# A change to a kernel

A Trainium2 kernel in Tile. Each change is traced through the code before it is run; then its result is given, and at the end why.

## The kernel

This version passes the check below.

~~~python
from contextlib import ExitStack
import concourse.bass as bass
import concourse.tile as tile
from concourse import mybir
from concourse.masks import make_identity
from concourse._compat import with_exitstack
F32 = mybir.dt.float32
F32R = mybir.dt.float32r
BF16 = mybir.dt.bfloat16
U16 = mybir.dt.uint16
I32 = mybir.dt.int32
AF = mybir.ActivationFunctionType
ALU = mybir.AluOpType
AX = mybir.AxisListType
P = 128
HALF = 512
EPS = 1e-5
@with_exitstack
def general_path(
    ctx: ExitStack,
    tc: tile.TileContext,
    x: bass.AP,
    adj: bass.AP,
    nodemask: bass.AP,
    g_weight: bass.AP,
    g_w_ih: bass.AP,
    g_w_hh: bass.AP,
    g_b_ih: bass.AP,
    g_b_hh: bass.AP,
    c_w: bass.AP,
    c_b: bass.AP,
    c_gamma: bass.AP,
    c_beta: bass.AP,
    out: bass.AP,
):
    nc = tc.nc
    B, N, C = x.shape
    L = g_weight.shape[0]
    NB = N // P
    NH = N // HALF
    BH = HALF // P
    assert C == P
    const = ctx.enter_context(tc.tile_pool(name="const", bufs=1))
    adjp = ctx.enter_context(tc.tile_pool(name="adjp", bufs=10))
    work = ctx.enter_context(tc.tile_pool(name="work", bufs=2))
    small = ctx.enter_context(tc.tile_pool(name="small", bufs=2))
    dram = ctx.enter_context(tc.tile_pool(name="dram", bufs=1, space=bass.MemoryType.DRAM))
    ps_m = ctx.enter_context(tc.tile_pool(name="ps_m", bufs=1, space=bass.MemoryType.PSUM))
    ps_t = ctx.enter_context(tc.tile_pool(name="ps_t", bufs=2, space=bass.MemoryType.PSUM))
    def acc(tag, name):
        return ps_m.tile([P, HALF], F32, tag=tag, name=name)
    def tmp(name):
        return ps_t.tile([P, HALF], F32, tag="tmp", name=name)
    adjT_d = [dram.tile([N, N], F32, tag=f"adjT{b}", name=f"adjT_d{b}") for b in range(B)]
    xmid_d = [dram.tile([N, C], F32, tag=f"xmid{b}", name=f"xmid_d{b}") for b in range(B)]
    def load_x(b):
        xt = work.tile([P, NB, C], F32, tag="x", name=f"x{b}")
        nc.sync.dma_start(xt, x[b].rearrange("(k p) c -> p k c", p=P))
        return xt
    def load_rows(src, name):
        ts = []
        for j in range(NB):
            t = adjp.tile([P, N], F32, tag="adj", name=f"{name}_{j}")
            nc.sync.dma_start(t, src[j * P : (j + 1) * P, :])
            ts.append(t)
        return ts
    ident = const.tile([P, P], F32, tag="ident", name="ident")
    make_identity(nc, ident)
    eps_t = const.tile([P, 1], F32, tag="eps", name="eps_t")
    nc.vector.memset(eps_t, EPS)
    x0 = load_x(0)
    w_g = const.tile([P, L, C], F32, tag="w_g", name="w_g")
    nc.sync.dma_start(w_g, g_weight.rearrange("l c d -> c l d"))
    w_c = const.tile([P, L, C], F32, tag="w_c", name="w_c")
    w_ihT = const.tile([P, L, 3 * C], F32, tag="w_ihT", name="w_ihT")
    w_hhT = const.tile([P, L, 3 * C], F32, tag="w_hhT", name="w_hhT")
    maskT = const.tile([P, B * NB], F32, tag="maskT", name="maskT")
    NV = 2 * 3 * L + 3 * L
    vecs = const.tile([P, NV], F32, tag="vecs", name="vecs")
    brz = const.tile([P, 3 * L], F32, tag="brz", name="brz")
    with tc.tile_pool(name="prep", bufs=2) as prep:
        for src, dst in ((g_w_hh, w_hhT), (g_w_ih, w_ihT)):
            for i in range(L):
                wn = prep.tile([P, 3, C], F32, tag="wn", name="wn")
                nc.scalar.dma_start(wn, src[i].rearrange("(g p) c -> p g c", p=P))
                pt = tmp("pt_w")
                for g in range(3):
                    nc.tensor.transpose(pt[:, g * P : (g + 1) * P], wn[:, g, :], ident)
                nc.vector.tensor_copy(dst[:, i, :], pt[:, : 3 * P])
        vn = prep.tile([NV, C], F32, tag="vn", name="vn")
        r0 = 0
        for src in (g_b_ih, g_b_hh):
            nc.scalar.dma_start(vn[r0 : r0 + 3 * L, :], src.rearrange("l (g c) -> (l g) c", c=C))
            r0 += 3 * L
        for src in (c_b, c_gamma, c_beta):
            nc.scalar.dma_start(vn[r0 : r0 + L, :], src)
            r0 += L
        pt = tmp("pt_v")
        nc.tensor.transpose(pt[:, :NV], vn, ident[:NV, :NV])
        nc.vector.tensor_copy(vecs, pt[:, :NV])
        nc.vector.tensor_add(brz, vecs[:, : 3 * L], vecs[:, 3 * L : 6 * L])
        mn = prep.tile([P, P], F32, tag="mn", name="mn")
        nc.scalar.dma_start(mn, nodemask.rearrange("b (k p) -> (b k) p", p=P))
        pt = tmp("pt_m")
        nc.tensor.transpose(pt[:, :P], mn, ident)
        nc.vector.tensor_copy(maskT, pt[:, : B * NB])
    nc.scalar.dma_start(w_c, c_w.rearrange("l c d -> c l d"))
    def b_in(i):
        return vecs[:, 3 * i + 2 : 3 * i + 3]
    def b_hn(i):
        return vecs[:, 3 * L + 3 * i + 2 : 3 * L + 3 * i + 3]
    def cvec(kind, i):
        o = 6 * L + kind * L + i
        return vecs[:, o : o + 1]
    feat_pool = ctx.enter_context(tc.tile_pool(name="feat", bufs=1))
    feat = [feat_pool.tile([P, N], F32, tag=f"f{b}", name=f"feat{b}") for b in range(B)]
    def norm_transposed(xt, name):
        stats = small.tile([P, NB, 6], F32, tag="ln_st", name=f"st_{name}")
        mv = small.tile([P, NB, 2], F32, tag="ln_mv", name=f"mv_{name}")
        for k in range(NB):
            nc.vector.bn_stats(stats[:, k, :], xt[:, k, :])
            nc.vector.bn_aggr(mv[:, k, :], stats[:, k, :])
        rs = small.tile([P, NB], F32, tag="ln_rs", name=f"rs_{name}")
        nc.scalar.activation(rs, mv[:, :, 1], AF.Sqrt, bias=eps_t)
        nc.vector.reciprocal(rs, rs)
        y = work.tile([P, NB, C], F32, tag="y", name=f"y_{name}", bufs=1)
        hT = work.tile([P, N], F32, tag="h", name=f"h_{name}", bufs=4)
        for hf in range(NH):
            pt = tmp(f"pt_{name}_{hf}")
            for q in range(BH):
                k = hf * BH + q
                nc.vector.tensor_scalar(
                    y[:, k, :], xt[:, k, :], mv[:, k, 0:1], rs[:, k : k + 1], ALU.subtract, ALU.mult
                )
                nc.tensor.transpose(pt[:, q * P : (q + 1) * P], y[:, k, :], ident)
            nc.scalar.activation(hT[:, hf * HALF : (hf + 1) * HALF], pt, AF.Relu)
        return hT
    def features_times(w, hT, hw, g, name):
        pt = tmp(f"hw_{name}_{g}")
        for q in range(BH):
            j = g * BH + q
            nc.tensor.matmul(pt[:, q * P : (q + 1) * P], hT[:, j * P : (j + 1) * P], w, start=True, stop=True)
        nc.vector.tensor_copy(hw[:, g * HALF : (g + 1) * HALF], pt)
    def aggregate(pm, hw, rows, g):
        for q in range(BH):
            j = g * BH + q
            for hf in range(NH):
                nc.tensor.matmul(
                    pm[hf],
                    hw[:, j * P : (j + 1) * P],
                    rows[j][:, hf * HALF : (hf + 1) * HALF],
                    start=(j == 0),
                    stop=(j == NB - 1),
                )
    def transpose_rows(b, rows, m):
        t = work.tile([P, N], F32, tag="adjT", name=f"adjT{b}_{m}", bufs=NB)
        for hf in range(NH):
            pt = tmp(f"pt_adj{b}_{m}_{hf}")
            for q in range(BH):
                nc.tensor.transpose(
                    pt[:, q * P : (q + 1) * P], rows[hf * BH + q][:, m * P : (m + 1) * P], ident
                )
            nc.scalar.copy(t[:, hf * HALF : (hf + 1) * HALF], pt)
        nc.scalar.dma_start(adjT_d[b][m * P : (m + 1) * P, :], t)
        return t
    def gru_layer(b, i, hT, rows, rowsT):
        nm = f"{b}_{i}"
        hw = work.tile([P, N], F32, tag="hw", name=f"ghw{nm}")
        pm = [acc(f"m{hf}", f"pm{nm}_{hf}") for hf in range(NH)]
        for g in range(NH):
            features_times(w_g[:, i, :], hT, hw, g, f"g{nm}")
            if i > 0:
                upto = -(-NB * ((i - 1) * NH + g + 1) // ((L - 1) * NH))
                while len(rowsT) < upto:
                    rowsT.append(transpose_rows(b, rows, len(rowsT)))
            aggregate(pm, hw, rows, g)
        new = work.tile([P, N], F32, tag="h", name=f"h{nm}", bufs=4)
        for hf in range(NH):
            cols = slice(hf * HALF, (hf + 1) * HALF)
            hin = hT[:, cols]
            m = work.tile([P, HALF], F32, tag="m", name=f"m{nm}_{hf}")
            nc.scalar.copy(m, pm[hf])
            pr, pz, phn, pxn = (acc(t, f"{t}{nm}_{hf}") for t in ("g_r", "g_z", "g_hn", "g_xn"))
            def part(po, wT, g, rhs, start, stop):
                nc.tensor.matmul(po, wT[:, i, g * C : (g + 1) * C], rhs, start=start, stop=stop)
            part(pr, w_hhT, 0, hin, True, False)
            part(pz, w_hhT, 1, hin, True, False)
            part(phn, w_hhT, 2, hin, True, True)
            part(pr, w_ihT, 0, m, False, True)
            part(pxn, w_ihT, 2, m, True, True)
            part(pz, w_ihT, 1, m, False, True)
            r = work.tile([P, HALF], F32, tag="r", name=f"r{nm}_{hf}")
            z = work.tile([P, HALF], F32, tag="z", name=f"z{nm}_{hf}")
            nc.scalar.activation(r, pr, AF.Sigmoid, bias=brz[:, 3 * i : 3 * i + 1])
            nc.vector.scalar_tensor_tensor(r, phn, b_hn(i), r, ALU.add, ALU.mult)
            nc.vector.tensor_add(r, pxn, r)
            nc.scalar.activation(z, pz, AF.Sigmoid, bias=brz[:, 3 * i + 1 : 3 * i + 2])
            nc.scalar.activation(r, r, AF.Tanh, bias=b_in(i))
            ho = new[:, cols]
            nc.vector.tensor_sub(ho, hin, r)
            nc.vector.tensor_mul(ho, ho, z)
            nc.vector.tensor_add(ho, ho, r)
        return new
    def conv_layer(b, i, hT, rows, stats, tags):
        hw = work.tile([P, N], F32, tag="hw", name=f"chw{b}_{i}")
        pm = [acc(t, f"pc{b}_{i}_{t}") for t in tags]
        for g in range(NH):
            features_times(w_c[:, i, :], hT, hw, g, f"c{b}_{i}")
        for g in range(NH):
            aggregate(pm, hw, rows, g)
        for hf in range(NH):
            dst = feat[b][:, hf * HALF : (hf + 1) * HALF]
            nc.scalar.activation(dst, pm[hf], AF.Relu, bias=cvec(0, i))
            nc.vector.bn_stats(stats[:, b * NH + hf, :], dst)
    def tail_norm(b, xt, hT):
        for hf in range(NH):
            pt = tmp(f"pt_x{b}_{hf}")
            for q in range(BH):
                k = hf * BH + q
                nc.tensor.transpose(pt[:, q * P : (q + 1) * P], hT[:, k * P : (k + 1) * P], ident)
            for q in range(BH):
                k = hf * BH + q
                nc.vector.scalar_tensor_tensor(
                    xt[:, k, :],
                    pt[:, q * P : (q + 1) * P],
                    maskT[:, b * NB + k : b * NB + k + 1],
                    xt[:, k, :],
                    ALU.mult,
                    ALU.add,
                )
        nc.gpsimd.dma_start(xmid_d[b].rearrange("(k p) c -> p k c", p=P), xt)
        return norm_transposed(xt, f"mid{b}")
    stats = small.tile([P, B * NH, 6], F32, tag="bn_st", name="stats0")
    xt = x0
    hT = norm_transposed(xt, "in0")
    behind = None
    for b in range(B):
        rows = load_rows(adj[b], f"adj{b}")
        rowsT = []
        hT = gru_layer(b, 0, hT, rows, rowsT)
        if behind is not None:
            conv_layer(b - 1, 0, *behind, stats, ("m0", "m1"))
        hT = gru_layer(b, 1, hT, rows, rowsT)
        if b + 1 < B:
            xt_next = load_x(b + 1)
            hT_next = norm_transposed(xt_next, f"in{b + 1}")
        for i in range(2, L):
            hT = gru_layer(b, i, hT, rows, rowsT)
        cT = tail_norm(b, xt, hT)
        behind = (cT, rowsT)
        if b + 1 < B:
            xt, hT = xt_next, hT_next
    conv_layer(B - 1, 0, *behind, stats, ("m0", "m1"))
    def affine(i, stats):
        mv = small.tile([P, 2], F32, tag="bn_mv", name=f"bn_mv{i}")
        nc.vector.bn_aggr(mv, stats.rearrange("p k s -> p (k s)"))
        sc = small.tile([P, 1], F32, tag="bn_sc", name=f"bn_sc{i}")
        sh = small.tile([P, 1], F32, tag="bn_sh", name=f"bn_sh{i}")
        nc.scalar.activation(sc, mv[:, 1:2], AF.Sqrt, bias=eps_t)
        nc.vector.reciprocal(sc, sc)
        nc.vector.tensor_mul(sc, sc, cvec(1, i))
        nc.vector.tensor_mul(sh, mv[:, 0:1], sc)
        nc.vector.tensor_sub(sh, cvec(2, i), sh)
        return sc, sh
    def normalized(b, i, sc, sh):
        hT = work.tile([P, N], F32, tag="h", name=f"bn{b}_{i}", bufs=4)
        nc.scalar.activation(hT, feat[b], AF.Identity, bias=sh, scale=sc)
        return hT
    sc, sh = affine(0, stats)
    for i in range(1, L):
        stats = small.tile([P, B * NH, 6], F32, tag="bn_st", name=f"stats{i}")
        for b in range(B):
            rows = load_rows(adjT_d[b], f"adjTl{b}_{i}")
            hT = normalized(b, i, sc, sh)
            conv_layer(b, i, hT, rows, stats, ("m0", "m1") if b % 2 == 0 else ("g_r", "g_z"))
        sc, sh = affine(i, stats)
    for b in range(B):
        xt = work.tile([P, NB, C], F32, tag="x", name=f"xo{b}")
        nc.sync.dma_start(xt, xmid_d[b].rearrange("(k p) c -> p k c", p=P))
        hT = normalized(b, L, sc, sh)
        for hf in range(NH):
            pt = tmp(f"pt_o{b}_{hf}")
            for q in range(BH):
                k = hf * BH + q
                nc.tensor.transpose(pt[:, q * P : (q + 1) * P], hT[:, k * P : (k + 1) * P], ident)
            xh = xt[:, hf * BH : (hf + 1) * BH, :].rearrange("p k c -> p (k c)")
            nc.vector.tensor_add(xh, pt, xh)
        nc.gpsimd.dma_start(out[b].rearrange("(k p) c -> p k c", p=P), xt)
@with_exitstack
def exact_path(
    ctx: ExitStack,
    tc: tile.TileContext,
    flag_i,
    x: bass.AP,
    adj: bass.AP,
    nodemask: bass.AP,
    g_weight: bass.AP,
    g_w_ih: bass.AP,
    g_w_hh: bass.AP,
    g_b_ih: bass.AP,
    g_b_hh: bass.AP,
    c_w: bass.AP,
    c_b: bass.AP,
    c_gamma: bass.AP,
    c_beta: bass.AP,
    out: bass.AP,
):
    nc = tc.nc
    B, N, C = x.shape
    L = g_weight.shape[0]
    NB = N // P
    NH = N // HALF
    BH = HALF // P
    assert C == P
    const = ctx.enter_context(tc.tile_pool(name="const", bufs=1))
    small = ctx.enter_context(tc.tile_pool(name="small", bufs=2))
    dram = ctx.enter_context(tc.tile_pool(name="dram", bufs=1, space=bass.MemoryType.DRAM))
    ps_m = ctx.enter_context(tc.tile_pool(name="ps_m", bufs=1, space=bass.MemoryType.PSUM))
    ps_t = ctx.enter_context(tc.tile_pool(name="ps_t", bufs=2, space=bass.MemoryType.PSUM))
    def acc(tag, name):
        return ps_m.tile([P, HALF], F32, tag=tag, name=name)
    def tmp(name):
        return ps_t.tile([P, HALF], F32, tag="tmp", name=name)
    adjT_d = [dram.tile([P, NB, N], BF16, tag=f"adjT{b}", name=f"adjT_d{b}") for b in range(B)]
    xmid_d = [dram.tile([N, C], F32, tag=f"xmid{b}", name=f"xmid_d{b}") for b in range(B)]
    hmid_d = [dram.tile([P, N], F32, tag=f"hmid{b}", name=f"hmid_d{b}") for b in range(B)]
    ident = const.tile([P, P], F32, tag="ident", name="ident")
    make_identity(nc, ident)
    eps_t = const.tile([P, 1], F32, tag="eps", name="eps_t")
    nc.vector.memset(eps_t, EPS)
    ones = const.tile([P, 1], F32, tag="ones", name="ones")
    nc.vector.memset(ones, 1.0)
    low = const.tile([P, B * NB], F32, tag="low", name="low")
    w_c = const.tile([P, L, C], F32, tag="w_c", name="w_c")
    w_mT = const.tile([P, L, 3 * C], F32, tag="w_mT", name="w_mT")
    w_hhT = const.tile([P, L, 3 * C], F32, tag="w_hhT", name="w_hhT")
    maskT = const.tile([P, B * NB], F32, tag="maskT", name="maskT")
    NV = 2 * 3 * L + 3 * L
    vecs = const.tile([P, NV], F32, tag="vecs", name="vecs")
    brz = const.tile([P, 3 * L], F32, tag="brz", name="brz")
    def b_in(i):
        return vecs[:, 3 * i + 2 : 3 * i + 3]
    def b_hn(i):
        return vecs[:, 3 * L + 3 * i + 2 : 3 * L + 3 * i + 3]
    def cvec(kind, i):
        o = 6 * L + kind * L + i
        return vecs[:, o : o + 1]
    def load_weights(prep):
        w_g = prep.tile([P, L, C], F32, tag="w_g", name="w_g", bufs=1)
        nc.sync.dma_start(w_g, g_weight.rearrange("l c d -> c l d"))
        for src in (g_w_hh, g_w_ih):
            for i in range(L):
                wn = prep.tile([P, 3, C], F32, tag="wn", name="wn")
                nc.scalar.dma_start(wn, src[i].rearrange("(g p) c -> p g c", p=P))
                pt = tmp("pt_w")
                for g in range(3):
                    nc.tensor.transpose(pt[:, g * P : (g + 1) * P], wn[:, g, :], ident)
                if src is g_w_hh:
                    nc.vector.tensor_copy(w_hhT[:, i, :], pt[:, : 3 * P])
                    continue
                w_ihT = prep.tile([P, 3 * C], F32, tag="w_ihT", name="w_ihT", bufs=1)
                nc.vector.tensor_copy(w_ihT, pt[:, : 3 * P])
                pg = tmp("pt_g")
                nc.tensor.transpose(pg[:, :P], w_g[:, i, :], ident)
                w_gT = prep.tile([P, P], F32, tag="w_gT", name="w_gT", bufs=1)
                nc.vector.tensor_copy(w_gT, pg[:, :P])
                pw = tmp("pt_wm")
                nc.tensor.matmul(pw[:, : 3 * P], w_gT, w_ihT, start=True, stop=True)
                nc.vector.tensor_copy(w_mT[:, i, :], pw[:, : 3 * P])
        vn = prep.tile([NV, C], F32, tag="vn", name="vn", bufs=1)
        r0 = 0
        for src in (g_b_ih, g_b_hh):
            nc.scalar.dma_start(vn[r0 : r0 + 3 * L, :], src.rearrange("l (g c) -> (l g) c", c=C))
            r0 += 3 * L
        for src in (c_b, c_gamma, c_beta):
            nc.scalar.dma_start(vn[r0 : r0 + L, :], src)
            r0 += L
        pt = tmp("pt_v")
        nc.tensor.transpose(pt[:, :NV], vn, ident[:NV, :NV])
        nc.vector.tensor_copy(vecs, pt[:, :NV])
        nc.vector.tensor_add(brz, vecs[:, : 3 * L], vecs[:, 3 * L : 6 * L])
        mn = prep.tile([P, P], F32, tag="mn", name="mn", bufs=1)
        nc.scalar.dma_start(mn, nodemask.rearrange("b (k p) -> (b k) p", p=P))
        pt = tmp("pt_m")
        nc.tensor.transpose(pt[:, :P], mn, ident)
        nc.vector.tensor_copy(maskT, pt[:, : B * NB])
        nc.scalar.dma_start(w_c, c_w.rearrange("l c d -> c l d"))
    def features_times(work, w, hT, hw, g, name):
        pt = tmp(f"hw_{name}_{g}")
        for q in range(BH):
            j = g * BH + q
            src = hT[:, j * P : (j + 1) * P]
            if w is None:
                nc.tensor.transpose(pt[:, q * P : (q + 1) * P], src, ident)
            else:
                nc.tensor.matmul(pt[:, q * P : (q + 1) * P], src, w, start=True, stop=True)
        cols = slice(g * HALF, (g + 1) * HALF)
        nc.scalar.copy(hw[0][:, cols], pt)
        nc.vector.tensor_sub(hw[1][:, cols], pt, hw[0][:, cols].bitcast(F32))
    def aggregate(pm, hw, rows, g):
        for q in range(BH):
            j = g * BH + q
            for s in range(2):
                for hf in range(NH):
                    nc.tensor.matmul(
                        pm[hf],
                        hw[s][:, j * P : (j + 1) * P],
                        rows[j][:, hf * HALF : (hf + 1) * HALF],
                        start=(j == 0 and s == 0),
                        stop=(j == NB - 1 and s == 1),
                    )
    with ExitStack() as st:
        rowp = st.enter_context(tc.tile_pool(name="rowp", bufs=18))
        work = st.enter_context(tc.tile_pool(name="work", bufs=2))
        rawd = st.enter_context(tc.tile_pool(name="rawd", bufs=2, space=bass.MemoryType.DRAM))
        def load_x(b):
            xt = work.tile([P, NB, C], F32, tag="x", name=f"x{b}", bufs=4)
            nc.scalar.dma_start(xt, x[b].rearrange("(k p) c -> p k c", p=P))
            return xt
        cast, raws = {}, {}
        def load_rows_first(b):
            ts = []
            for j in range(NB):
                f = work.tile([P, N], F32, tag="h", name=f"first{b}_{j}", bufs=7)
                nc.sync.dma_start(f, adj[b][j * P : (j + 1) * P, :])
                t = rowp.tile([P, N], F32R, tag="row", name=f"row{b}_{j}")
                if j % 2 == 0:
                    nc.scalar.copy(t, f)
                else:
                    nc.gpsimd.tensor_copy(t, f)
                look(b, f, j)
                ts.append(t)
            transpose_rows(b, ts)
            return ts
        def copy_rows(b):
            raws[b] = rawd.tile([N, N], F32, tag="raw", name=f"raw{b}")
            with tc.issue_after(cast[b - 2].ins):
                for j in range(NB):
                    nc.gpsimd.dma_start(raws[b][j * P : (j + 1) * P, :], adj[b][j * P : (j + 1) * P, :])
        def load_rows(b):
            ts = []
            for j in range(NB):
                t = rowp.tile([P, N], F32R, tag="row", name=f"row{b}_{j}")
                nc.sync.dma_start(t.bitcast(F32), raws[b][j * P : (j + 1) * P, :])
                ts.append(t)
            transpose_rows(b, ts)
            return ts
        def look(b, row, j):
            lows = row.bitcast(U16).rearrange("p (n t) -> p n t", t=2)[:, :, 0]
            k = b * NB + j
            nc.vector.tensor_reduce(low[:, k : k + 1], lows, axis=AX.X, op=ALU.max)
        def transpose_rows(b, rows):
            adjT = work.tile([P, NB, N], BF16, tag="adjT", name=f"adjT{b}", bufs=1)
            for j in range(NB):
                t = work.tile([P, N], BF16, tag="half", name=f"half{b}_{j}", bufs=4)
                cast[b] = nc.gpsimd.tensor_copy(t, rows[j].bitcast(F32))
                nc.sync.dma_start_transpose(adjT[:, :, j * P : (j + 1) * P], t)
            nc.gpsimd.dma_start(adjT_d[b], adjT)
        def norm(xt, y, name):
            stats = small.tile([P, NB, 6], F32, tag="ln_st", name=f"st_{name}")
            mv = small.tile([P, NB, 2], F32, tag="ln_mv", name=f"mv_{name}")
            for k in range(NB):
                nc.vector.bn_stats(stats[:, k, :], xt[:, k, :])
                nc.vector.bn_aggr(mv[:, k, :], stats[:, k, :])
            rs = small.tile([P, NB], F32, tag="ln_rs", name=f"rs_{name}")
            nc.scalar.activation(rs, mv[:, :, 1], AF.Sqrt, bias=eps_t)
            nc.vector.reciprocal(rs, rs)
            ms = small.tile([P, NB], F32, tag="ln_ms", name=f"ms_{name}")
            nc.vector.scalar_tensor_tensor(ms, mv[:, :, 0], -1.0, rs, ALU.mult, ALU.mult)
            for k in range(NB):
                nc.scalar.activation(
                    y[:, k * P : (k + 1) * P], xt[:, k, :], AF.Relu, bias=ms[:, k : k + 1], scale=rs[:, k : k + 1]
                )
        def turn(y, name):
            hT = work.tile([P, N], F32, tag="h", name=f"h_{name}", bufs=7)
            for hf in range(NH):
                pt = tmp(f"pt_{name}_{hf}")
                for q in range(BH):
                    k = hf * BH + q
                    nc.tensor.transpose(pt[:, q * P : (q + 1) * P], y[:, k * P : (k + 1) * P], ident)
                nc.scalar.copy(hT[:, hf * HALF : (hf + 1) * HALF], pt)
            return hT
        def tail_norm(b, xt, hT):
            for hf in range(NH):
                pt = tmp(f"pt_x{b}_{hf}")
                for q in range(BH):
                    k = hf * BH + q
                    nc.tensor.transpose(pt[:, q * P : (q + 1) * P], hT[:, k * P : (k + 1) * P], ident)
                for q in range(BH):
                    k = hf * BH + q
                    nc.vector.scalar_tensor_tensor(
                        xt[:, k, :],
                        pt[:, q * P : (q + 1) * P],
                        maskT[:, b * NB + k : b * NB + k + 1],
                        xt[:, k, :],
                        ALU.mult,
                        ALU.add,
                    )
            y = work.tile([P, N], F32, tag="h", name=f"y_mid{b}", bufs=7)
            norm(xt, y, f"mid{b}")
            nc.scalar.dma_start(xmid_d[b].rearrange("(k p) c -> p k c", p=P), xt)
            return b, y
        def tail_turn(b, y):
            nc.scalar.dma_start(hmid_d[b], turn(y, f"mid{b}"))
        class Stream:
            def __init__(self, first):
                self.b, self.i, self.tag = first, 0, "AB"[first % 2]
                self.done = None
                self.prepare(first, first_x[first])
                self.prepare_turn()
                self.take(load_rows_first)
                self.looks = NB
            def prepare(self, b, xt):
                y = work.tile([P, N], F32, tag=f"y{self.tag}", name=f"y_in{b}", bufs=1)
                norm(xt, y, f"in{b}")
                self.ready = b, xt, y
            def prepare_turn(self):
                b, xt, y = self.ready
                self.ready = xt, y, turn(y, f"in{b}")
            def take(self, load=load_rows):
                self.xt, self.y, self.hT = self.ready
                self.rows = load(self.b)
                self.looks = 0
                if self.b + 2 < B:
                    copy_rows(self.b + 2)
            def split_step(self):
                nm = f"{self.b}_{self.i}"
                self.hw = [
                    work.tile([P, N], F32R, tag=f"hw{self.tag}{s}", name=f"ghw{s}_{nm}", bufs=1) for s in range(2)
                ]
                for g in range(NH):
                    if self.i > 0:
                        features_times(work, None, self.hT, self.hw, g, f"g{nm}")
                        continue
                    hi, lo, y = (t[:, g * HALF : (g + 1) * HALF] for t in (*self.hw, self.y))
                    nc.scalar.copy(hi, y)
                    nc.vector.tensor_sub(lo, y, hi.bitcast(F32))
            def agg_step(self, g):
                if g == 0:
                    self.pm = [acc(f"m{hf}", f"pm{self.b}_{self.i}_{hf}") for hf in range(NH)]
                aggregate(self.pm, self.hw, self.rows, g)
                if g == NH - 1:
                    self.m = []
                    for hf in range(NH):
                        m = work.tile([P, HALF], F32, tag="m", name=f"m{self.b}_{self.i}_{hf}", bufs=4)
                        nc.scalar.copy(m, self.pm[hf])
                        self.m.append(m)
            def gate_step(self, hf):
                i, nm = self.i, f"{self.b}_{self.i}_{hf}"
                if hf == 0:
                    self.new = work.tile([P, N], F32, tag="h", name=f"h{nm}", bufs=7)
                cols = slice(hf * HALF, (hf + 1) * HALF)
                hin, m = self.hT[:, cols], self.m[hf]
                pr, pz, phn, pxn = (acc(t, f"{t}{nm}") for t in ("g_r", "g_z", "g_hn", "g_xn"))
                def part(po, wT, g, rhs, start, stop):
                    nc.tensor.matmul(po, wT[:, i, g * C : (g + 1) * C], rhs, start=start, stop=stop)
                part(pr, w_hhT, 0, hin, True, False)
                part(pr, w_mT, 0, m, False, True)
                part(phn, w_hhT, 2, hin, True, True)
                part(pxn, w_mT, 2, m, True, True)
                part(pz, w_hhT, 1, hin, True, False)
                part(pz, w_mT, 1, m, False, True)
                r = work.tile([P, HALF], F32, tag="r", name=f"r{nm}")
                z = work.tile([P, HALF], F32, tag="z", name=f"z{nm}")
                nc.scalar.activation(r, pr, AF.Sigmoid, bias=brz[:, 3 * i : 3 * i + 1])
                nc.vector.scalar_tensor_tensor(r, phn, b_hn(i), r, ALU.add, ALU.mult)
                nc.vector.tensor_add(r, pxn, r)
                nc.scalar.activation(r, r, AF.Tanh, bias=b_in(i))
                nc.scalar.activation(z, pz, AF.Sigmoid, bias=brz[:, 3 * i + 1 : 3 * i + 2])
                ho = self.new[:, cols]
                nc.vector.tensor_sub(ho, hin, r)
                nc.vector.tensor_mul(ho, ho, z)
                last = nc.vector.tensor_add(ho, ho, r)
                if i == 0:
                    self.seen = last
                if hf == NH - 1:
                    self.hT = self.new
                    self.i += 1
            def behind(self):
                if self.done:
                    tail_turn(*self.done)
                    self.done = None
            def ahead(self):
                if self.b + 2 >= B:
                    return
                if self.i == 1:
                    self.next_x = load_x(self.b + 2)
                if self.i == 2:
                    self.prepare(self.b + 2, self.next_x)
                if self.i == 3:
                    self.prepare_turn()
            def finish(self):
                if self.i == L:
                    self.done = tail_norm(self.b, self.xt, self.hT)
                    self.b, self.i = self.b + 2, 0
                    if self.b < B:
                        self.take()
            def look_on(self):
                if self.i == 0 or self.looks == NB:
                    return
                with tc.issue_after(self.seen.ins):
                    for _ in range(3):
                        if self.looks < NB:
                            look(self.b, self.rows[self.looks], self.looks)
                            self.looks += 1
        first_x = [load_x(b) for b in range(2)]
        with tc.tile_pool(name="prep", bufs=3) as prep:
            load_weights(prep)
        sa, sb = Stream(0), Stream(1)
        def half_step(one, two, first=False):
            if one.i > 0:
                one.split_step()
            if not first:
                two.gate_step(0)
                two.gate_step(1)
            if one.i == 0:
                one.split_step()
            one.agg_step(0)
            one.behind()
            if not first:
                two.ahead()
            one.look_on()
            one.agg_step(1)
            if not first:
                two.finish()
        for s in range(B // 2 * L):
            half_step(sa, sb, s == 0)
            half_step(sb, sa)
        sb.gate_step(0)
        sa.behind()
        sb.gate_step(1)
        sb.finish()
        sb.behind()
    worst = small.tile([P, 1], F32, tag="worst", name="worst")
    nc.vector.tensor_reduce(worst, low, axis=AX.X, op=ALU.max)
    pt = tmp("pt_flag")
    nc.tensor.matmul(pt[:1, :1], worst, ones, start=True, stop=True)
    nc.vector.tensor_copy(flag_i, pt[:1, :1])
    feat_pool = ctx.enter_context(tc.tile_pool(name="feat", bufs=1))
    adjp = ctx.enter_context(tc.tile_pool(name="adjp", bufs=12))
    work = ctx.enter_context(tc.tile_pool(name="work2", bufs=2))
    feat = [feat_pool.tile([P, N], F32, tag=f"f{b}", name=f"feat{b}") for b in range(B)]
    def load_adjT(b, i):
        ts = []
        for j in range(NB):
            t = adjp.tile([P, N], BF16, tag="packed", name=f"packed{b}_{i}_{j}")
            nc.sync.dma_start(t, adjT_d[b][:, j, :])
            r = adjp.tile([P, N], F32R, tag="wide", name=f"wide{b}_{i}_{j}")
            if j % 3 == 1:
                nc.scalar.copy(r, t)
            else:
                nc.vector.tensor_copy(r, t)
            ts.append(r)
        return ts
    def affine(i, stats):
        mv = small.tile([P, 2], F32, tag="bn_mv", name=f"bn_mv{i}")
        nc.vector.bn_aggr(mv, stats.rearrange("p k s -> p (k s)"))
        sc = small.tile([P, 1], F32, tag="bn_sc", name=f"bn_sc{i}")
        sh = small.tile([P, 1], F32, tag="bn_sh", name=f"bn_sh{i}")
        nc.scalar.activation(sc, mv[:, 1:2], AF.Sqrt, bias=eps_t)
        nc.vector.reciprocal(sc, sc)
        nc.vector.tensor_mul(sc, sc, cvec(1, i))
        nc.vector.tensor_mul(sh, mv[:, 0:1], sc)
        nc.vector.tensor_sub(sh, cvec(2, i), sh)
        return sc, sh
    def conv_input(b, i, aff):
        hT = work.tile([P, N], F32, tag="h", name=f"bn{b}_{i}")
        if i == 0:
            nc.sync.dma_start(hT, hmid_d[b])
        else:
            nc.scalar.activation(hT, feat[b], AF.Identity, bias=aff[1], scale=aff[0])
        return hT
    def conv_hw(b, i, hT):
        hw = [work.tile([P, N], F32R, tag=f"hw{s}", name=f"chw{s}_{b}_{i}") for s in range(2)]
        for g in range(NH):
            features_times(work, w_c[:, i, :], hT, hw, g, f"c{b}_{i}")
        return hw
    def conv_out(b, i, hw, rows, stats):
        pm = [acc(t, f"pc{b}_{i}_{t}") for t in (("m0", "m1") if b % 2 == 0 else ("g_r", "g_z"))]
        for g in range(NH):
            aggregate(pm, hw, rows, g)
        for hf in range(NH):
            dst = feat[b][:, hf * HALF : (hf + 1) * HALF]
            nc.scalar.activation(dst, pm[hf], AF.Relu, bias=cvec(0, i))
            nc.vector.bn_stats(stats[:, b * NH + hf, :], dst)
    aff = None
    for i in range(L):
        stats = small.tile([P, B * NH, 6], F32, tag="bn_st", name=f"stats{i}")
        hw = conv_hw(0, i, conv_input(0, i, aff))
        for b in range(B):
            rows = load_adjT(b, i)
            hw_next = conv_hw(b + 1, i, conv_input(b + 1, i, aff)) if b + 1 < B else None
            conv_out(b, i, hw, rows, stats)
            hw = hw_next
        aff = affine(i, stats)
    for b in range(B):
        xt = work.tile([P, NB, C], F32, tag="x", name=f"xo{b}", bufs=4)
        nc.sync.dma_start(xt, xmid_d[b].rearrange("(k p) c -> p k c", p=P))
        hT = conv_input(b, L, aff)
        for hf in range(NH):
            pt = tmp(f"pt_o{b}_{hf}")
            for q in range(BH):
                k = hf * BH + q
                nc.tensor.transpose(pt[:, q * P : (q + 1) * P], hT[:, k * P : (k + 1) * P], ident)
            xh = xt[:, hf * BH : (hf + 1) * BH, :].rearrange("p k c -> p (k c)")
            nc.vector.tensor_add(xh, pt, xh)
        nc.gpsimd.dma_start(out[b].rearrange("(k p) c -> p k c", p=P), xt)
@with_exitstack
def kernel_body(ctx: ExitStack, tc: tile.TileContext, *args):
    nc = tc.nc
    flagp = ctx.enter_context(tc.tile_pool(name="flagp", bufs=1))
    flag_i = flagp.tile([1, 1], I32, tag="flag", name="flag_i")
    exact_path(tc, flag_i, *args)
    inexact = nc.values_load(flag_i, min_val=0, max_val=1 << 24)
    with tc.If(inexact > 0):
        general_path(tc, *args)
_INS = [
    "x",
    "adj",
    "nodemask",
    "L0_gnn_weight",
    "L0_gnn_w_ih",
    "L0_gnn_w_hh",
    "L0_gnn_b_ih",
    "L0_gnn_b_hh",
    "L1_gnn_W",
    "L1_gnn_b",
    "L1_gnn_gamma",
    "L1_gnn_beta",
]
_OUTS = [((16, 1024, 128), "float32")]
def kernel(**inputs):
    import numpy as _np
    import concourse.bacc as _bacc
    import concourse.tile as _tile
    from concourse import mybir as _mybir
    from concourse.bass_utils import run_bass_kernel_spmd as _run
    nc = _bacc.Bacc("TRN2", target_bir_lowering=False, num_devices=1)
    arrays, args = {}, []
    for name in _INS:
        a = _np.ascontiguousarray(inputs[name])
        arrays[f"in_{name}_dram"] = a
        args.append(nc.dram_tensor(f"in_{name}_dram", a.shape, _mybir.dt.from_np(a.dtype), kind="ExternalInput").ap())
    for i, (shape, dtype) in enumerate(_OUTS):
        dt = _mybir.dt.from_np(_np.dtype(dtype))
        args.append(nc.dram_tensor(f"out_{i}_dram", shape, dt, kind="ExternalOutput").ap())
    with _tile.TileContext(nc) as tc:
        kernel_body(tc, *args)
    r = _run(nc, [arrays], core_ids=[0])
    got = tuple(r.results[0][f"out_{i}_dram"] for i in range(len(_OUTS)))
    return got[0]
~~~

## The check

Each version is built for the chip and then run in the instruction-level simulator with its race detector on. The run must end, and the outputs must be finite and agree with the reference within bounds. A version can fail by a data race, a semaphore race, a deadlock, NaN or inf, wrong values, a read of memory that it has not written, or a refusal by the build. The simulator fills memory that was never written with NaN and refuses most reads of bytes that still belong to an earlier tile. Tile gives a tile its slot at its first write; tiles of one tag take their slots in the order in which the code first writes them, while other ready work may be reordered; a deadlock over slots is found when the kernel is built.

## Change 1, to the kernel above

~~~diff
--- before.py
+++ after.py
@@ -413,11 +413,11 @@
         rowp = st.enter_context(tc.tile_pool(name="rowp", bufs=18))
         work = st.enter_context(tc.tile_pool(name="work", bufs=2))
         rawd = st.enter_context(tc.tile_pool(name="rawd", bufs=2, space=bass.MemoryType.DRAM))
-        def load_x(b):
+        def load_x(b, eng):
             xt = work.tile([P, NB, C], F32, tag="x", name=f"x{b}", bufs=4)
-            nc.scalar.dma_start(xt, x[b].rearrange("(k p) c -> p k c", p=P))
+            eng.dma_start(xt, x[b].rearrange("(k p) c -> p k c", p=P))
             return xt
-        cast, raws = {}, {}
+        raws = {}
         def load_rows_first(b):
             ts = []
             for j in range(NB):
@@ -430,32 +430,26 @@
                     nc.gpsimd.tensor_copy(t, f)
                 look(b, f, j)
                 ts.append(t)
-            transpose_rows(b, ts)
             return ts
         def copy_rows(b):
             raws[b] = rawd.tile([N, N], F32, tag="raw", name=f"raw{b}")
-            with tc.issue_after(cast[b - 2].ins):
-                for j in range(NB):
-                    nc.gpsimd.dma_start(raws[b][j * P : (j + 1) * P, :], adj[b][j * P : (j + 1) * P, :])
+            for j in range(NB):
+                nc.gpsimd.dma_start(raws[b][j * P : (j + 1) * P, :], adj[b][j * P : (j + 1) * P, :])
         def load_rows(b):
             ts = []
             for j in range(NB):
                 t = rowp.tile([P, N], F32R, tag="row", name=f"row{b}_{j}")
                 nc.sync.dma_start(t.bitcast(F32), raws[b][j * P : (j + 1) * P, :])
                 ts.append(t)
-            transpose_rows(b, ts)
             return ts
         def look(b, row, j):
             lows = row.bitcast(U16).rearrange("p (n t) -> p n t", t=2)[:, :, 0]
             k = b * NB + j
             nc.vector.tensor_reduce(low[:, k : k + 1], lows, axis=AX.X, op=ALU.max)
-        def transpose_rows(b, rows):
-            adjT = work.tile([P, NB, N], BF16, tag="adjT", name=f"adjT{b}", bufs=1)
-            for j in range(NB):
-                t = work.tile([P, N], BF16, tag="half", name=f"half{b}_{j}", bufs=4)
-                cast[b] = nc.gpsimd.tensor_copy(t, rows[j].bitcast(F32))
-                nc.sync.dma_start_transpose(adjT[:, :, j * P : (j + 1) * P], t)
-            nc.gpsimd.dma_start(adjT_d[b], adjT)
+        def transpose_rows(b, row, j, adjT):
+            t = work.tile([P, N], BF16, tag="half", name=f"half{b}_{j}", bufs=4)
+            nc.gpsimd.tensor_copy(t, row.bitcast(F32))
+            nc.sync.dma_start_transpose(adjT[:, :, j * P : (j + 1) * P], t)
         def norm(xt, y, name):
             stats = small.tile([P, NB, 6], F32, tag="ln_st", name=f"st_{name}")
             mv = small.tile([P, NB, 2], F32, tag="ln_mv", name=f"mv_{name}")
@@ -498,10 +492,10 @@
                     )
             y = work.tile([P, N], F32, tag="h", name=f"y_mid{b}", bufs=7)
             norm(xt, y, f"mid{b}")
-            nc.scalar.dma_start(xmid_d[b].rearrange("(k p) c -> p k c", p=P), xt)
+            nc.gpsimd.dma_start(xmid_d[b].rearrange("(k p) c -> p k c", p=P), xt)
             return b, y
         def tail_turn(b, y):
-            nc.scalar.dma_start(hmid_d[b], turn(y, f"mid{b}"))
+            nc.gpsimd.dma_start(hmid_d[b], turn(y, f"mid{b}"))
         class Stream:
             def __init__(self, first):
                 self.b, self.i, self.tag = first, 0, "AB"[first % 2]
@@ -521,8 +515,6 @@
                 self.xt, self.y, self.hT = self.ready
                 self.rows = load(self.b)
                 self.looks = 0
-                if self.b + 2 < B:
-                    copy_rows(self.b + 2)
             def split_step(self):
                 nm = f"{self.b}_{self.i}"
                 self.hw = [
@@ -584,7 +576,7 @@
                 if self.b + 2 >= B:
                     return
                 if self.i == 1:
-                    self.next_x = load_x(self.b + 2)
+                    self.next_x = load_x(self.b + 2, nc.gpsimd)
                 if self.i == 2:
                     self.prepare(self.b + 2, self.next_x)
                 if self.i == 3:
@@ -596,14 +588,20 @@
                     if self.b < B:
                         self.take()
             def look_on(self):
-                if self.i == 0 or self.looks == NB:
+                if self.i == 0:
                     return
+                if self.i == 1:
+                    if self.b + 2 < B:
+                        copy_rows(self.b + 2)
+                    adjT = work.tile([P, NB, N], BF16, tag="adjT", name=f"adjT{self.b}", bufs=1)
+                    for j in range(NB):
+                        transpose_rows(self.b, self.rows[j], j, adjT)
+                    nc.gpsimd.dma_start(adjT_d[self.b], adjT)
                 with tc.issue_after(self.seen.ins):
-                    for _ in range(3):
-                        if self.looks < NB:
-                            look(self.b, self.rows[self.looks], self.looks)
-                            self.looks += 1
-        first_x = [load_x(b) for b in range(2)]
+                    while self.looks < min(3 * self.i, NB):
+                        look(self.b, self.rows[self.looks], self.looks)
+                        self.looks += 1
+        first_x = [load_x(b, nc.sync) for b in range(2)]
         with tc.tile_pool(name="prep", bufs=3) as prep:
             load_weights(prep)
         sa, sb = Stream(0), Stream(1)
@@ -623,14 +621,15 @@
             one.agg_step(1)
             if not first:
                 two.finish()
-        for s in range(B // 2 * L):
-            half_step(sa, sb, s == 0)
-            half_step(sb, sa)
-        sb.gate_step(0)
-        sa.behind()
-        sb.gate_step(1)
-        sb.finish()
-        sb.behind()
+        with tc.manual_schedule(engines={mybir.EngineType.Pool, mybir.EngineType.SP}):
+            for s in range(B // 2 * L):
+                half_step(sa, sb, s == 0)
+                half_step(sb, sa)
+            sb.gate_step(0)
+            sa.behind()
+            sb.gate_step(1)
+            sb.finish()
+            sb.behind()
     worst = small.tile([P, 1], F32, tag="worst", name="worst")
     nc.vector.tensor_reduce(worst, low, axis=AX.X, op=ALU.max)
     pt = tmp("pt_flag")
~~~

### Trace

1. Hunks in order.
 - `load_x(b, eng)`: the issuing queue becomes a parameter; tag "x", bufs=4, unchanged. `cast` is dropped.
 - `load_rows_first`, `load_rows`: the `transpose_rows` calls leave.
 - `copy_rows`: `issue_after(cast[b - 2].ins)` leaves; still 8 Pool DMAs into a "raw" DRAM tile.
 - `transpose_rows(b, row, j, adjT)`: one row per call; tags "half" (4) and "adjT" (1) stay.
 - `tail_norm`, `tail_turn`: the `xmid_d` and `hmid_d` stores move from ACT to Pool.
 - `take`: loses `copy_rows`. `ahead`: loads x through `nc.gpsimd`.
 - `look_on`: at `i == 1` gains copies, 8 transposes and the adjT store; the look count becomes `min(3 * self.i, NB)`.
 - `first_x`: loads on SP.
 - The main loop and its tail go under `tc.manual_schedule` for Pool and SP.

2. New names and operands. `load_x` is called as `load_x(b, nc.sync)` and `load_x(self.b + 2, nc.gpsimd)`, so both callers match. No `cast` reference remains. The x DMA is F32 DRAM to F32 SBUF, with partition as dim 0 and contiguous 128-element runs, and contains no cast or transpose, so either queue may issue it. The `xmid_d` and `hmid_d` stores are plain F32 copies. `transpose_rows` keeps its cast on Pool from SBUF to SBUF, and its transpose stays on SP, a HWDGE issuer, with a 2-byte dtype. No operand is illegal by these rules.

3. Is every `raws[b]` written before `load_rows(b)` reads it? With N=1024, NB=8 and B=16, stream A begins at b=0, i=0. In trip s=0 `look_on` returns at `if self.i == 0`. `half_step(sb, sa)` then runs A's gates and i becomes 1. At s=1 A is `one` with i=1, so `copy_rows(2)` runs. A's `finish` reaches `self.i == L` only after the last gate pair, then `take()` reads `raws[2]`. B copies `raws[3]` in the second half of s=1. In a middle trip, b=4 at i=1 copies `raws[6]`; b=14 and b=15 skip by `if self.b + 2 < B`, and `finish` skips `take` at 16 and 17. `look_on` runs once per layer as `one`, so there is no second copy. Every read has its writer.

4. The raw tiles: bufs=2. `raws[2]` and `raws[3]` are written first. `raws[4]` is first written when A is at b=2, i=1, after `load_rows(2)` in code order. The removed `issue_after` added only issue order on Pool. In code order `self.rows = load(self.b)` in `take` precedes that `look_on`.

5. Are all `low` columns written? L is not printed. In the passing version three looks were made per layer with i>0; eight columns need three such layers, so L is at least 4. The new loop does 3, then 6, then min(9,8)=8. For the first two streams `self.looks = NB`, since all eight looks ran in `load_rows_first`; their `while` body is empty. `self.seen` is set by `if i == 0: self.seen = last` before i can become 1. All 128 columns stand before `tensor_reduce(worst, low, ...)`.

6. Is adjT stored for every b, including the first streams? The old early return `self.looks == NB` would have skipped b=0 and b=1, but the condition is now only `self.i == 0`. Thus b=0..15 each reach `i == 1` once, and the eight column blocks `j * P : (j + 1) * P` cover N=1024. `nc.gpsimd.dma_start(adjT_d[self.b], adjT)` follows all eight and reads a fully written tile. `load_adjT` comes long after, on the tracked DRAM tile.

7. Could fixed order on Pool and SP close a cycle over "half" or "adjT"? Pool order for A at i=1: 8 copy DMAs, 8 casts, adjT store. SP order: 8 transposes. Cast 4 takes half's first slot again and needs transpose 0, which needs cast 0 and the adjT slot. For b=0 that slot is free; for b=1 it needs Pool's adjT store for b=0, which precedes every b=1 cast in Pool order. The store needs transposes 0..7 of its own b, whose casts stand earlier. SP ahead of transpose 0 holds only earlier row loads or transposes. Each edge points back in code order, so no cycle closes here.

8. Row slots: 18 with 8 rows per stream. `load_rows(2)` takes row tiles 16..23: two go into free slots and six wait for b=0 rows. Their readers are all aggregates, the casts (now at i=1) and the looks (complete by i=3), all earlier than `finish` in code. SP waits at the third load while PE finishes b=0's last layer, which needs m, hw and PSUM results, and the b=0 casts already stand earlier on Pool. The b=3 loads and transposes behind SP's head are not needed to release b=0. Closed by `two.finish()` standing after A's last `agg_step` and gates.

9. The "x" slots and moved stores. Live x tiles: x0, x1, then x2 and x3, filling 4. `load_x(4)` is called at A's b=2, i=1 and reuses x0's slot. x0's last readers are `norm` and the Pool store to `xmid_d`, both in `tail_norm(0)`, earlier in code order. Pool may stall at that store until DVE updates `xt`; those updates need the last hidden state, not a later Pool instruction. For `hmid_d`, Pool stalls on `turn`'s ACT copies, which need PE, ident, y_mid and a tag "h" slot. Tag "h" keeps the same order of writers, and its releases include this store, which is earlier than any later reuse. No new overcommitment.

10. Order at `behind`, `ahead` and `finish`: the Pool sequence in one half step is hmid store, next x load, copies/casts/adjT store, xmid store. Does agg_step(0) of b=2 depend on something later on Pool? It needs `rows` from SP and `hw`; raws[2] was written by Pool trips earlier. `prepare(b+2)` at i==2 uses `next_x` loaded at i==1, and `prepare_turn` at i==3 follows it. Nothing waits on a later Pool command.

11. DMA hazards. The Trainium skill's DMA page says completion is not FIFO and that a dependent DMA must wait on the completion semaphore. Pairs that depend include copy then row load, xmid store then x reload, transpose then adjT store. All are through tile objects, for which Tile generates waits. The same page warns of two concurrent transposing streams; here every transpose is issued from SP, so there is one stream. Space: no tag gains bytes.

12. The builder's own treatment of `tc.manual_schedule` is not shown; taken as program order on two engines, no conflict follows. The nested `issue_after` inside it traces only VectorE looks, an engine outside the set.

13. Weighing: no fault was found. The riskiest access is the transposes moved to i=1, coupling in-order Pool and SP through "half" and "adjT" with bufs=1; it is closed by `nc.gpsimd.dma_start(adjT_d[self.b], adjT)` standing before the next stream's casts. The remaining risk is the unseen scheduling context finding a deadlock or refusing. The forecast is that the version passes.

Verdict before the run: it passes the check (chance of passing: 77 in 100).

### Result

The version passed the check.

## Why change 1 passed

A near version deadlocked:

~~~text
DeadlockException: Deadlock detected!
Tile adjT1_785 (needed by I-797, InstDmaTransposeAnt from kernel.py::452) is waiting for a slot of tag 'adjT' of pool 'work' (bufs=1); all of that tag's slots are held by adjT0_639.
Tile half0_4_934 (needed by I-935, InstTensorCopy from kernel.py::451) is waiting for a slot of tag 'half' of pool 'work' (bufs=4); all of that tag's slots are held by half0_3_931, half1_0_795, half1_1_798, half1_2_801.
Tile g_r2_0_1_1548 (needed by I-1552, InstMatmult from kernel.py::548) is waiting for a slot of tag 'g_r' of pool 'ps_m' (bufs=1); all of that tag's slots are held by g_r2_0_0_1528.
[cut]
~~~

From that version to this one:

~~~diff
--- before.py
+++ after.py
@@ -504,5 +504,5 @@
                 self.prepare_turn()
                 self.take(load_rows_first)
-                self.looked = True
+                self.looks = NB
             def prepare(self, b, xt):
                 y = work.tile([P, N], F32, tag=f"y{self.tag}", name=f"y_in{b}", bufs=1)
@@ -515,5 +515,5 @@
                 self.xt, self.y, self.hT = self.ready
                 self.rows = load(self.b)
-                self.turned, self.looked = 0, False
+                self.looks = 0
             def split_step(self):
                 nm = f"{self.b}_{self.i}"
@@ -591,18 +591,15 @@
                 if self.i == 0:
                     return
-                if self.turned == 0:
-                    self.adjT = work.tile([P, NB, N], BF16, tag="adjT", name=f"adjT{self.b}", bufs=1)
+                if self.i == 1:
                     if self.b + 2 < B:
                         copy_rows(self.b + 2)
-                if self.turned == NB:
-                    return
-                for j in range(self.turned, min(self.turned + 3, NB)):
-                    if not self.looked:
-                        with tc.issue_after(self.seen.ins):
-                            look(self.b, self.rows[j], j)
-                    transpose_rows(self.b, self.rows[j], j, self.adjT)
-                self.turned = min(self.turned + 3, NB)
-                if self.turned == NB:
-                    nc.gpsimd.dma_start(adjT_d[self.b], self.adjT)
+                    adjT = work.tile([P, NB, N], BF16, tag="adjT", name=f"adjT{self.b}", bufs=1)
+                    for j in range(NB):
+                        transpose_rows(self.b, self.rows[j], j, adjT)
+                    nc.gpsimd.dma_start(adjT_d[self.b], adjT)
+                with tc.issue_after(self.seen.ins):
+                    while self.looks < min(3 * self.i, NB):
+                        look(self.b, self.rows[self.looks], self.looks)
+                        self.looks += 1
         first_x = [load_x(b, nc.sync) for b in range(2)]
         with tc.tile_pool(name="prep", bufs=3) as prep:
~~~

The risk is the single "adjT" slot (`bufs=1`) shared by both streams, with Pool and SP fixed under `tc.manual_schedule`. `look_on` keeps it safe: at `self.i == 1` one call issues `for j in range(NB): transpose_rows(...)` and then `nc.gpsimd.dma_start(adjT_d[self.b], adjT)`. All eight b=0 transposes and the store therefore precede b=1's first cast and transpose, so every wait points backwards.

The near version issued at most three rows per call, `range(self.turned, min(self.turned + 3, NB))`, and stored only at `self.turned == NB`. `half_step` alternates streams, so b=1's first three rows followed b=0's first three.

The message shows the result. I-797 needs adjT1 while adjT0 holds the only slot. adjT0 could be released only after b=0's remaining transposes and store, which stand later. The "half" slots hold half1_0, half1_1, half1_2 and half0_3, so half0_4 cannot be cast. The g_r2_0_1 wait is likely downstream.

The rule is the message's own slot wait plus code order; that `manual_schedule` keeps program order is likely, its definition not being printed. The earlier passing kernel issued all eight transposes and the store together inside `transpose_rows`, called from `load_rows_first` and `load_rows`.

The trace in hindsight. Step 7 decided it: cast 4 needs transpose 0, b=1's first transpose needs b=0's store, and that store precedes every b=1 cast.

One side claim in step 7 is false: "SP ahead of transpose 0 holds only earlier row loads or transposes". SP also carries the two `first_x` loads and `w_g`, all issued earlier, so the conclusion stands. Step 8 also counts the looks among the readers of b=0's rows; for b=0 they read `f` in `load_rows_first`, by `look(b, f, j)`, so those rows have fewer readers and its conclusion stands too.

The other counts hold on recount: 18 row slots leave 2 free and 6 of b=2's loads waiting, and 16 × 8 gives 128 `low` columns. Step 12 rested on an assumption about `tc.manual_schedule`; the pass settles that the build accepts it here and finds no cycle. Hardware behaviour: not run.

To carry over. When work on a tag with `bufs=1` is spread over calls that alternate between two streams on engines kept in order, check that one stream's last use and store are issued before the other stream's first write of that tag.
